# A change to a kernel

A Trainium2 kernel in Tile. Each change is traced through the code before it is run; then its result is given, and at the end why.

## The inputs

The reference program's inputs, by name, type and shape:

~~~text
x: float32 [2708, 128]
adj: float32 [2708, 2708]
L0_gnn_W: float32 [128, 128]
L0_gnn_b: float32 [128]
L1_gnn_Wq: float32 [1024, 128]
L1_gnn_Wk: float32 [1024, 128]
L1_gnn_Wv: float32 [1024, 128]
L1_gnn_Wo: float32 [128, 1024]
L2_gnn_W_n: float32 [128, 128]
L2_gnn_b_n: float32 [128]
L2_gnn_W_c: float32 [128, 128]
L2_gnn_b_c: float32 [128]
L2_gnn_gamma: float32 [128]
L2_gnn_beta: float32 [128]
L3_gnn_weight: float32 [128, 128]
L3_gnn_bias: float32 [128]
L3_gnn_w1: float32 [128, 256]
L3_gnn_b1: float32 [128]
~~~

## The kernel

This version passes the check below. Parts that the changes do not touch are left out, as marked.

~~~python
from contextlib import ExitStack
from itertools import chain
import concourse.bass as bass
import concourse.tile as tile
from concourse import mybir
from concourse.masks import make_identity
from concourse._compat import with_exitstack
FP = mybir.dt.float32
AF = mybir.ActivationFunctionType
ALU = mybir.AluOpType
AX = mybir.AxisListType
PSUM = bass.MemoryType.PSUM
DRAM = bass.MemoryType.DRAM
P = 128
BF = mybir.dt.bfloat16
BK = 512
HEAD = 8
GRP = 4
SLOT = 32
KS = 16
SEG = 5
CAND = 8 * SEG
ROOM = (16, 9, 8, 7, 7, 7, 6, 6, 6, 5, 5, 5, 5, 4, 4, 4, 4, 3, 3, 3, 2, 2)
STAY = 8
I32 = mybir.dt.int32
U32 = mybir.dt.uint32
MOST = 2.0**15
MAX_ADJ = 37
MAX_LOGIT = 0.225
C0, C1, C2, C3 = 0.99998689, 1.00002928, 0.502102, 0.16624528
F_ONE, B_ALL = 64, 5
LIN, XX, YY, XY, YYY, F_END = 1, 5, 15, 25, 41, 61
def _cuts(n, w):
    return [(s, min(w, n - s)) for s in range(0, n, w)]
# ... lines 35 to 57 left out
):
    nc = tc.nc
    N, C = x.shape
    assert C == P
    HD = wq.shape[0]
    assert HD == C * HEAD
    KC = HD // P
    NG = C // GRP
    rows = _cuts(N, P)
    NT = len(rows)
    NF = N // P
    REM = N - NF * P
    cols = _cuts(N, BK)
    NC = len(cols)
    assert NC <= 6
    assert NT == len(ROOM)
    EPS = 1e-5
    const = ctx.enter_context(tc.tile_pool(name="const", bufs=1))
    keep = ctx.enter_context(tc.tile_pool(name="keep", bufs=1))
    dram = ctx.enter_context(tc.tile_pool(name="dram", bufs=1, space=DRAM))
    ident = const.tile([P, P], FP, name="ident")
    make_identity(nc, ident)
    ones = const.tile([P, P], FP, name="ones")
    nc.gpsimd.memset(ones, 1.0)
    eps = const.tile([P, 1], FP, name="eps")
    nc.gpsimd.memset(eps, EPS)
    x_sb = keep.tile([P, NT, C], FP, name="x_sb")
    deg = keep.tile([P, NT], FP, name="deg")
    nc.gpsimd.memset(deg, 1.0)
    REC = 2 * KS + 1
    rec = keep.tile([P, NT, REC], I32, name="rec")
# ... lines 89 to 91 left out
    for t, (r0, _) in enumerate(rows):
        nc.gpsimd.iota(rec[:, t, 2 * KS :], pattern=[[0, 1]], base=r0, channel_multiplier=1)
    srt = keep.tile([P, NT, REC], I32, name="srt")
# ... lines 95 to 97 left out
    list_d = dram.tile([N, REC], I32, name="list_d")
    s_at = keep.tile([P, NT], I32, name="s_at")
    l_nbr = keep.tile([P, NT, KS], I32, name="l_nbr")
    l_val = keep.tile([P, NT, KS], FP, name="l_val")
    full = keep.tile([P, 1], FP, name="full")
    below = keep.tile([P, 2 * NT], FP, name="below")
    nc.gpsimd.memset(below, 0.0)
    ovf = keep.tile([1, 1], I32, name="ovf")
    few = keep.tile([P, 1], FP, name="few")
    flag = keep.tile([1, 2], I32, name="flag")
# ... lines 108 to 110 left out
    eighth = keep.tile([P, SEG], FP, name="eighth")
    nc.gpsimd.memset(eighth, 0.0)
    def neighbours(t, sz, a, pool, seg0, at48):
        cv = pool.tile([P, 2, CAND], FP, name="n_cv")
        ci = pool.tile([P, CAND], I32, name="n_ci")
# ... lines 116 to 122 left out
        pos = pool.tile([P, KS], I32, name="n_pos")
# ... lines 124 to 136 left out
        fl = pool.tile([P, CAND + KS], FP, name="n_fl")
# ... lines 138 to 141 left out
        hot = pool.tile([P, KS, CAND], FP, name="n_hot")
# ... lines 143 to 161 left out
        col = pool.tile([P, KS], FP, name="n_col")
        nc.vector.reduce_sum(col[:sz], hot[:sz, :, :SEG], axis=AX.X)
        nc.gpsimd.tensor_copy(nbr[:sz, t], col[:sz])
        yield
    def load_rows(eng, dst, src):
        if NF:
            eng.dma_start(dst[:, :NF], src[: NF * P].rearrange("(t p) c -> p t c", p=P))
        if REM:
            eng.dma_start(dst[:REM, NF], src[NF * P :])
    def store_rows(eng, dst, src):
        if NF:
            eng.dma_start(dst[: NF * P].rearrange("(t p) c -> p t c", p=P), src[:, :NF])
        if REM:
            eng.dma_start(dst[NF * P :], src[:REM, NF])
    load_rows(nc.sync, x_sb, x)
    pre = ExitStack()
    bp = pre.enter_context(tc.tile_pool(name="l01", bufs=1))
    hT = bp.tile([C, N], FP, name="hT")
    with ExitStack() as ph:
        lp = ph.enter_context(tc.tile_pool(name="l0", bufs=1))
        hp = ph.enter_context(tc.tile_pool(name="l0_h", bufs=3))
        np_ = ph.enter_context(tc.tile_pool(name="l0_n", bufs=2))
        ap = ph.enter_context(tc.tile_pool(name="l0_adj", bufs=4))
        tp = ph.enter_context(tc.tile_pool(name="l0_adjT", bufs=STAY))
        ps = ph.enter_context(tc.tile_pool(name="l0_ps", bufs=3, space=PSUM))
        pm = ph.enter_context(tc.tile_pool(name="l0_pm", bufs=2, space=PSUM))
        pa = ph.enter_context(tc.tile_pool(name="l0_pa", bufs=1, space=PSUM))
        def weight_turned(src, name):
            nat = ap.tile([P, KC, C], FP, name=f"{name}_nat", tag="a_nat")
            nc.sync.dma_start(nat, src.rearrange("(t p) c -> p t c", p=P))
            dst = bp.tile([P, HD], FP, name=name)
            for i0, iw in _cuts(KC, 4):
                pt = ps.tile([P, BK], FP, name="w_ps", tag="tr")
                for i in range(iw):
                    nc.tensor.transpose(pt[:, i * P : (i + 1) * P], nat[:, i0 + i], ident)
                nc.vector.tensor_copy(dst[:, i0 * P : (i0 + iw) * P], pt[:, : iw * P])
            return dst
        w0_sb = lp.tile([C, C], FP, name="w0_sb")
        nc.sync.dma_start(w0_sb, w0)
        b0_sb = lp.tile([P, C], FP, name="b0_sb")
        nc.sync.dma_start(b0_sb, b0.partition_broadcast(P))
        def rows_of_adj(t):
            r0, sz = rows[t]
            a = ap.tile([P, N], FP, name="a_nat", tag="a_nat")
            nc.sync.dma_start(a[:sz], adj[r0 : r0 + sz])
            return a
        def turned(t, a, both):
            sz = rows[t][1]
            at = tp.tile([P, NT, P], FP, name="a_tr")
            for m0, mw in _cuts(NT, 4):
                pt = ps.tile([P, 4, P], FP, name="a_ps", tag="tr")
# ... lines 213 to 224 left out
        dinv = lp.tile([P, NT], FP, name="dinv")
        fc = lp.tile([P, NT, C], FP, name="fc")
        junk = lp.tile([P, N], BF, name="junk")
        mv = lp.tile([P, NT, 2], FP, name="mv_0")
        nc.gpsimd.memset(mv, 1.0)
        with tc.manual_schedule():
# ... lines 231 to 235 left out
            for t, (_, sz) in enumerate(rows):
                st = hp.tile([P, nc.vector.BN_STATS_DIM], FP, name="ln_st")
                nc.vector.bn_stats(st[:sz], x_sb[:sz, t])
                nc.vector.bn_aggr(mv[:sz, t], st[:sz])
            rstd = lp.tile([P, NT], FP, name="rstd_0")
            nc.scalar.activation(rstd, mv[:, :, 1], AF.Sqrt, bias=eps)
            nc.vector.reciprocal(rstd, rstd)
            seg_i = lp.tile([P, SEG, 8], I32, name="seg_i")
            nc.gpsimd.iota(seg_i, pattern=[[seg_w, SEG], [0, 8]], base=0, channel_multiplier=0)
            seg0 = lp.tile([P, CAND], FP, name="seg0")
            nc.gpsimd.tensor_copy(seg0, seg_i.rearrange("p s e -> p (s e)"))
            at_i = lp.tile([P, CAND], I32, name="at_i")
            nc.gpsimd.iota(at_i, pattern=[[1, CAND]], base=0, channel_multiplier=0)
            at48 = lp.tile([P, CAND], FP, name="at48")
# ... lines 250 to 268 left out
            def normed_in(t0, tw):
                hg = hp.tile([P, 4, C], FP, name="h_1", bufs=2)
# ... lines 271 to 282 left out
                pt = ps.tile([P, BK], FP, name="ln_ps", tag="tr")
# ... lines 284 to 288 left out
                pf = ps.tile([P, 4, C], FP, name="fc_ps", tag="tr")
# ... lines 290 to 313 left out
            sums0 = [pa.tile([P, 4, C], FP, name=f"l0_s{g}") for g in range(-(-STAY // 4))]
# ... lines 315 to 363 left out
            rs1 = lp.tile([P, NT], FP, name="rs1")
            normed = []
            def normed_rows(t0, tw):
                hg = hp.tile([P, 4, C], FP, name="h_1", bufs=2)
                for t in range(t0, t0 + tw):
                    sz = rows[t][1]
                    st = hp.tile([P, nc.vector.BN_STATS_DIM], FP, name="ln_st")
# ... lines 371 to 387 left out
                pt = ps.tile([P, BK], FP, name="ln_ps", tag="tr")
# ... lines 389 to 396 left out
            def norm(n):
                for _ in range(n):
                    while normed and next(normed[0], "done") == "done":
                        normed.pop(0)
# ... lines 401 to 403 left out
            def product(t):
                sz = rows[t][1]
                at = there.pop(t)
                po = pm.tile([P, C], FP, name="l0_o", tag="mm")
                for m, (_, mz) in enumerate(rows):
                    nc.tensor.matmul(
                        po[:sz], at[:mz, m, :sz], fc[:mz, m], start=m == 0, stop=m == NT - 1
                    )
                return po
            def added(t, po):
                sz = rows[t][1]
                nc.vector.scalar_tensor_tensor(
                    x_sb[:sz, t], po[:sz], dinv[:sz, t : t + 1], x_sb[:sz, t],
                    ALU.mult, ALU.add,
                )
                if groups and sum(groups[0]) == t + 1:
                    normed.append(normed_rows(*groups.pop(0)))
            def positive(t):
                at = there.pop(t)
                for i, a in enumerate((at[:, :NF], at[:REM, NF:])):
                    n = a.shape[0]
                    nc.scalar.activation(
                        junk[:n, : a.shape[1] * P].rearrange("p (t c) -> p t c", c=P),
                        a, AF.Relu, scale=-1.0, accum_out=below[:n, 2 * t + i : 2 * t + i + 1],
                    )
            pos = {}
            positive(0)
            for t in range(STAY, NT):
# ... lines 432 to 434 left out
                sz = rows[t][1]
                if t not in early:
                    found.append([neighbours(t, sz, a, np_, seg0, at48), 0])
                    look(2)
# ... lines 439 to 458 left out
    di_d = dram.tile([N, 1], FP, name="di_d")
    di = keep.tile([P, NT, 1], FP, name="di")
# ... lines 461 to 464 left out
    VW = HEAD + 1
    QKV = 3 * HEAD + 1
    q_at, k_at, v_at = (slice(i * HEAD, (i + 1) * HEAD) for i in range(3))
    qkv_d = dram.tile([N * (P - 1) + NT * P, QKV], FP, name="qkv_d")
    o_d = dram.tile([N * P, HEAD], FP, name="o_d")
    q_n = dram.tile([NT * P, C, HEAD], FP, name="q_n")
    kv_n = dram.tile([NT * P, C, 2 * HEAD], FP, name="kv_n")
    more_n = dram.tile([NT * P, C, VW], FP, name="more_n")
    o_g = dram.tile([NG // 2, P, 2, GRP * NT * VW], FP, name="o_g")
    SHARED = 8
    WHOLE = N // NT
    LEFT = N - WHOLE * NT
    assert WHOLE < P and 0 < LEFT < NT
    USED = WHOLE + 1
    def load_group(eng, dst, g):
        for i in range(GRP):
            r0 = (g * GRP + i) * N
            eng.dma_start(
                dst[:, i].rearrange("p t k -> p (t k)"),
                qkv_d[r0 : r0 + P * NT].rearrange("(p t) k -> p (t k)", t=NT),
            )
    def store_heads(eng, h0, src):
        flat = o_d[h0 * N : (h0 + src.shape[1]) * N].rearrange("(i n) k -> i n k", n=N)
        even = WHOLE // 16 * 16
        for p0, p1, nt in ((0, even, NT), (even, WHOLE, NT), (WHOLE, WHOLE + 1, LEFT)):
            eng.dma_start(
                flat[:, p0 * NT : p0 * NT + (p1 - p0) * nt].rearrange(
                    "i (p t) k -> p i (t k)", t=nt
                ),
                src[p0:p1, :, :nt].rearrange("p i t k -> p i (t k)"),
            )
    def store_nodes(eng, dst, src):
        eng.dma_start(dst.rearrange("(p t) k -> p t k", t=NT), src)
    top = keep.tile([P, 4], FP, name="top")
    most2 = keep.tile([P, 2, C], FP, name="most2")
    x1_d = dram.tile([N, C], FP, name="x1_d")
    store_rows(nc.sync, x1_d, x_sb)
    def in_order(pool, ps):
        B = KS + 1
        cnt = pool.tile([P, NT], FP, name="s_cnt")
        on = pool.tile([P, NT, KS], FP, name="s_on")
        nc.vector.tensor_scalar(on, nval, 0.0, None, ALU.is_gt)
        nc.vector.reduce_sum(cnt, on, axis=AX.X)
        ki = pool.tile([P, B, NT], I32, name="s_ki")
        nc.gpsimd.iota(ki, pattern=[[-1, B], [0, NT]], base=KS, channel_multiplier=0)
        ui = pool.tile([P, P], I32, name="s_ui")
        nc.gpsimd.iota(ui, pattern=[[1, P]], base=0, channel_multiplier=-1)
        yield
        up = pool.tile([P, P], FP, name="s_up")
        nc.vector.tensor_copy(up, ui)
        nc.vector.tensor_scalar(up, up, 0.0, None, ALU.is_gt)
        is_in = pool.tile([P, B, NT], FP, name="s_in")
# ... lines 517 to 522 left out
        W = B * NT
        pt = ps.tile([P, BK], FP, name="s_tot", tag="tr")
        nc.tensor.matmul(pt[:, :W], ones, flat_in, start=True, stop=True)
        acc = [pool.tile([P, W], FP, name=f"s_acc{i}") for i in range(2)]
        nc.vector.memset(acc[0][:, :1], 0.0)
        nc.vector.tensor_copy(acc[0][:, 1:], pt[:, : W - 1])
        pt = ps.tile([P, BK], FP, name="s_pre", tag="tr")
        nc.tensor.matmul(pt[:, :W], up, flat_in, start=True, stop=True)
        pre = pool.tile([P, W], FP, name="s_before")
# ... lines 532 to 543 left out
        place = pool.tile([P, NT], FP, name="s_place")
# ... lines 545 to 548 left out
        yield
    def put_in_list(t):
        sz = rows[t][1]
        nc.gpsimd.indirect_dma_start(
            out=list_d,
            out_offset=bass.IndirectOffsetOnAxis(ap=s_at[:sz, t : t + 1], axis=0),
            in_=rec[:sz, t],
            in_offset=None,
        )
    W = keep.tile([P, B_ALL], FP, name="W")
    held = ctx.enter_context(tc.tile_pool(name="held", bufs=1, side="right"))
    fkp, fqp = ([held.tile([P, NT, 2, F_ONE], FP, name=f"f{e}{i}") for i in range(2)] for e in "kq")
    woT = held.tile([P, KC, C], FP, name="woT")
    wnT = held.tile([P, C], FP, name="wnT")
    wcT = held.tile([P, C], FP, name="wcT")
    w1T = held.tile([P, 2, C], FP, name="w1T")
    w3_sb = held.tile([C, C], FP, name="w3_sb")
    b3_sb = held.tile([1, C], FP, name="b3_sb")
    b1B = held.tile([P, C], FP, name="b1B")
    cb = held.tile([C, 4], FP, name="cb")
    bias, bc_sb, g_sb, be_sb = (cb[:, i : i + 1] for i in range(4))
    mv2 = held.tile([P, NT, 2], FP, name="mv2")
    nc.gpsimd.memset(mv2, 1.0)
    rs2 = held.tile([P, NT], FP, name="rs2")
    sh2 = held.tile([P, NT], FP, name="sh2")
    def late_weights(pool, psum):
        nat = pool.tile([P, 4, C], FP, name="l_nat")
# ... lines 576 to 581 left out
        wo_nat = pool.tile([P, HD], FP, name="wo_nat")
# ... lines 583 to 587 left out
        pt = psum.tile([P, 4, C], FP, name="l_tr", tag="mm")
# ... lines 589 to 595 left out
        for k0, kw in _cuts(KC, 4):
            pt = psum.tile([P, 4, C], FP, name="wo_tr", tag="mm")
# ... lines 598 to 601 left out
    def weights(pool, psum):
        r = pool.tile([1, 2, 2, F_ONE], FP, name="w_r")
        def put(row, v, o, n):
            nc.gpsimd.memset(r[:, row, :, o : o + n], v)
        def twos(row, v, o):
            put(row, 2.0 * v, o, 10)
            put(row, v, o + 3, 4)
# ... lines 609 to 632 left out
        pt = psum.tile([P, BK], FP, name="w_col", tag="mm")
# ... lines 634 to 645 left out
    early = att.enter_context(tc.tile_pool(name="early", bufs=1, side="right"))
    ps_m = att.enter_context(
        tc.tile_pool(name="l1_psm", bufs=1, space=PSUM, side="right")
    )
    D = C // 2
    NY = 2 * VW * B_ALL
    KV_BUFS = 2
    parts = [(0, NT // 2), (NT // 2, NT)]
    TM = max(b - a for a, b in parts)
    def features(mul, k, k2, f, most):
        T = k.shape[1]
        n = k.shape[0]
        gs = k[:, :, :HEAD].rearrange("p t (g e) -> p t g e", g=2)
        hs = k2[:, :, :HEAD].rearrange("p t (g e) -> p t g e", g=2)
        two = f[:, :, XX : XX + 20].rearrange("p t (g w) -> p t g w", g=2)
        yy = f[:, :, YY : YY + 10]
        def pair(e, o):
            w = 3 - e
            mul(
                two[..., o : o + w],
                gs[..., e : e + 1].to_broadcast([n, T, 2, w]),
                hs[..., e + 1 : 4],
            )
        def triple(o, left, right):
            w, v = left.shape[2], right.shape[2]
            if v == 1:
                mul(f[:, :, o : o + w], left, right.to_broadcast([n, T, w]))
            else:
                mul(
                    f[:, :, o : o + w * v].rearrange("p t (a b) -> p t a b", a=v),
                    left[:, :, None].to_broadcast([n, T, v, w]),
                    right[:, :, :, None].to_broadcast([n, T, v, w]),
                )
        def norms_of():
            n2 = early.tile([P, 2 * NT], FP, name="n2", bufs=2)
            nc.vector.tensor_reduce(n2, two[..., 3:7], axis=AX.XY, op=ALU.add)
            nc.vector.tensor_reduce(
                most, n2.rearrange("p (t i) -> p i t", i=2), axis=AX.X, op=ALU.max
            )
# ... lines 685 to 696 left out
    def prepare(g, got):
        raw = early.tile([P, GRP, NT, QKV], FP, name="raw", bufs=2)
        load_group(nc.sync, raw, g)
        for _ in range(4):
            yield
        got.append(raw)
        yield
    bqs = [early.tile([P, 2 * NT, 1 + HEAD], FP, name=f"bq{i}") for i in range(2)]
    for b in bqs:
        nc.gpsimd.memset(b, 1.0)
    wide = [early.tile([P, (TM - 1) * NY + P], FP, name=f"y{i}") for i in range(2)]
    mwp = [early.tile([P, P], FP, name=f"mw{i}") for i in range(2)]
    for b in wide + mwp:
        nc.gpsimd.memset(b, 0.0)
    def mul_v(o, x, y):
        nc.vector.tensor_tensor(o, x, y, ALU.mult)
    def mul_g(o, x, y):
        nc.gpsimd.tensor_tensor(o, x, y, ALU.mult)
    got = []
    orp = [early.tile([P, NT, GRP, VW], FP, name=f"o_raw{i}") for i in range(2)]
# ... lines 717 to 722 left out
    copied, turned_ = {}, {}
    def of_pair(d, at):
        i = 2 * (d % (GRP // 2))
        return got[d // (GRP // 2)][:, i : i + 2, :, at]
    def flat(a):
        return a.rearrange("p t i k -> p (t i) k")
    def copies(d, kq):
        nc.scalar.copy(kq[:, :, :, :HEAD].rearrange("p t i k -> p i t k"), of_pair(d, q_at))
        copied[d] = flat(kq)
    def keys(d):
        kv = early.tile([P, NT, 2, QKV - HEAD], FP, name="kv_t", bufs=KV_BUFS)
        nc.scalar.copy(kv.rearrange("p t i k -> p i t k"), of_pair(d, slice(HEAD, QKV)))
        turned_[d] = kv = flat(kv)
        fks[d] = fkp[d % 2]
        return features(mul_g, kv, kv, flat(fks[d]), most2[:, 1, 2 * d : 2 * d + 2])
    def with_values(d, h):
        t0, t1 = parts[h]
        T = 2 * (t1 - t0)
        kv = turned_[d][:, 2 * t0 : 2 * t1]
# ... lines 742 to 750 left out
    def queries(d):
        q = copied.pop(d)
        fqs[d] = fqp[d % 2]
        nc.scalar.copy(bqs[d % 2][:, :, 1:], q[:, :, :HEAD])
        return features(
            mul_v, q, bqs[d % 2][:, :, 1:], flat(fqs[d]), most2[:, 0, 2 * d : 2 * d + 2]
        )
    def moments(d, n0, n1):
        if d not in pms:
            pms[d] = ps_m.tile([P, BK], FP, name="m_ps")
# ... lines 761 to 770 left out
    def weighted(d):
        mws[d] = mwp[d % 2]
        m = pms.pop(d)
        n = VW * B_ALL
        for i in range(2):
            at = slice(i * F_ONE, i * F_ONE + F_END)
            nc.vector.tensor_tensor(
                mws[d][at, i * F_ONE : i * F_ONE + n].rearrange("p (k b) -> p k b", k=VW),
                m[at, i * n : i * n + n].rearrange("p (k b) -> p k b", k=VW),
                W[at, None].to_broadcast([F_END, VW, B_ALL]),
                ALU.mult,
            )
    FIRST = [(0, 4), (4, 8), (8, 11), (11, 17), (17, 22)]
    def opening():
# ... lines 785 to 791 left out
        def whole(part):
            for what in part.values():
                what()
                yield
        for _ in first:
# ... lines 797 to 801 left out
        copies(0, early.tile([P, NT, 2, QKV - HEAD], FP, name="kv_t", bufs=KV_BUFS))
        yield
        for _ in second:
# ... lines 805 to 814 left out
    with ExitStack() as ph:
        lp = ph.enter_context(tc.tile_pool(name="l1p", bufs=1))
        so = ph.enter_context(tc.tile_pool(name="l1p_so", bufs=1))
        op = ph.enter_context(tc.tile_pool(name="l1o", bufs=1))
        ps = ph.enter_context(tc.tile_pool(name="l1p_ps", bufs=1, space=PSUM))
        pm = ph.enter_context(tc.tile_pool(name="l1p_pm", bufs=6, space=PSUM))
        zero = lp.tile([NT * P - N, QKV], FP, name="zero")
        nc.gpsimd.memset(zero, 0.0)
        nc.sync.dma_start(qkv_d[N * P :], zero)
        HALF = C // 2
        with tc.manual_schedule():
            ots = [op.tile([P, C, QKV], FP, name=f"qkv{i}") for i in range(3)]
# ... lines 827 to 835 left out
            for t, (r0, sz) in enumerate(rows):
# ... lines 837 to 840 left out
                for i in range(3):
                    scale = (C**-0.5, 1.0, 1.0)[i]
                    for c0 in (0, HALF):
                        pq = pm.tile([P, BK], FP, name="qkv_ps", tag="mm")
# ... lines 845 to 868 left out
    held2 = ctx.enter_context(tc.tile_pool(name="held2", bufs=1, reuse_waits="tile"))
    nkv = [held2.tile([P, NT, C], FP, name=f"n_kv{i}") for i in range(2)]
# ... lines 871 to 874 left out
    def rows_of_adj2(i):
        t = in_turn[i]
        r0, sz = rows[t]
        natural[t] = four[i % 4]
        nc.sync.dma_start(natural[t][:sz], adj[r0 : r0 + sz])
    def measured(t):
        sz = rows[t][1]
        st = held2.tile([P, nc.vector.BN_STATS_DIM], FP, name="st2", bufs=3)
        nc.vector.bn_stats(st[:sz], x_sb[:sz, t])
        nc.vector.bn_aggr(mv2[:sz, t], st[:sz])
    def normed2(t0, t1):
# ... lines 886 to 891 left out
        for t in range(t0, t1):
# ... lines 893 to 897 left out
            yield
    def turned2(t0, t1, pt, copy):
        s0 = rows[t0][0]
        w = rows[t1 - 1][0] + rows[t1 - 1][1] - s0
        for t in range(t0, t1):
            sz = rows[t][1]
            o = (t - t0) * P
            nc.tensor.transpose(pt[:, o : o + sz], h2[:sz, t], ident[:sz, :sz])
        copy(hT2[:, s0 : s0 + w], pt[:, :w])
    turning, adding, known = [], [], []
    def project_out(both, turn_bank, sum_bank, woT, t):
        r0, sz = rows[t]
        nat, oT = both
        nc.sync.dma_start(
            nat[:sz], o_d[r0 * P : (r0 + sz) * P].rearrange("(p c) k -> p (c k)", c=P)
# ... lines 913 to 924 left out
        for j in range(KC // 4):
            nc.scalar.copy(
                oT[:, 4 * j : 4 * j + 4, :sz],
                pt[:, j].rearrange("p (k c) -> p k c", k=4)[:, :, :sz],
# ... lines 929 to 946 left out
    LOAD, SOON = 4, 1
    with ExitStack() as ph:
        lp = ph.enter_context(tc.tile_pool(name="l1_c", bufs=1, reuse_waits="tile"))
        big = ph.enter_context(tc.tile_pool(name="l1_big", bufs=5, reuse_waits="tile"))
        tm = ph.enter_context(tc.tile_pool(name="l1_tm", bufs=2, reuse_waits="tile"))
        sm = ph.enter_context(tc.tile_pool(name="l1_sm", bufs=2, reuse_waits="tile"))
        ftp = ph.enter_context(tc.tile_pool(name="l1_ft", bufs=2, reuse_waits="tile"))
        ps_t = ph.enter_context(tc.tile_pool(name="l1_pst", bufs=1, space=PSUM, reuse_waits="tile"))
        ps_g = ph.enter_context(tc.tile_pool(name="l1_psg", bufs=2, space=PSUM, reuse_waits="tile"))
        ps_v = ph.enter_context(tc.tile_pool(name="l1_psv", bufs=1, space=PSUM, reuse_waits="tile"))
        ps_q = ph.enter_context(tc.tile_pool(name="l1_psq", bufs=1, space=PSUM, reuse_waits="tile"))
        ps_c = ph.enter_context(tc.tile_pool(name="l1_psc", bufs=1, space=PSUM, reuse_waits="tile"))
        cw = s_val
        def sums(g, ro):
            nc.sync.dma_start(o_g[g // 2][:, g % 2], ro.rearrange("p t i k -> p (t i k)"))
        served = []
        def by_node():
            raws, loaded = {}, []
            def load():
                if own:
                    j = own.pop(0)
                    raws[j] = big.tile([P, GRP, NT, QKV], FP, name="n_raw", tag="big")
                    load_group(nc.sync, raws[j], j)
            own = list(range(SHARED, NG))
            todo = own[:]
            for _ in range(2):
                load()
                yield
            first, placed = 0, 0
            while todo or first < SHARED:
                pair = (first, first + 1)
                if first < SHARED and (not todo or len(got) == first + 2):
                    while len(got) < first + 2:
                        yield
                    first += 2
                else:
                    pair = (todo.pop(0), todo.pop(0))
                kv = nkv[pair[0] // 2 % 2].rearrange(
                    "p t (j i e k) -> p t j i e k", j=2, i=GRP, e=2
                )
                qn = big.tile([P, NT, 2, GRP, HEAD], FP, name="n_q", tag="big")
                for j in pair:
                    if j >= SHARED:
                        load()
                    raw = raws.pop(j) if j >= SHARED else got[j]
                    for dst, src in (
                        (kv[:, :, j % 2, :, 0], k_at),
                        (kv[:, :, j % 2, :, 1], v_at),
                        (qn[:, :, j % 2], q_at),
                    ):
                        nc.scalar.copy(dst, raw[:, :, :, src].rearrange("p i t k -> p t i k"))
                        yield
                        yield
                    if placed < NT:
                        put_in_list(placed)
                        placed += 1
                if pair[0] < SHARED:
                    served.append(pair)
                hs = slice(pair[0] * GRP, (pair[1] + 1) * GRP)
                store_nodes(
                    nc.sync,
                    kv_n[:, hs].rearrange("n i k -> n (i k)"),
                    kv.rearrange("p t j i e k -> p t (j i e k)"),
                )
                store_nodes(
                    nc.sync,
                    q_n[:, hs].rearrange("n i k -> n (i k)"),
                    qn.rearrange("p t j i k -> p t (j i k)"),
                )
            yield
        def sorted_rows():
            load_rows(nc.sync, srt, list_d)
            for _ in range(4):
                yield
            four_ = big.tile([P, 4, NT, KS], FP, name="s_four", tag="big")
            over, num, own_v, same = (four_[:, i] for i in range(4))
            nc.gpsimd.memset(over, 0.0)
            for t, room in enumerate(ROOM):
                c0 = min(room, KS - 1)
                nc.gpsimd.tensor_copy(over[:, t, c0:], s_val[:, t, c0:])
            yield
            own_n = sm.tile([P, NT, 1], FP, name="s_own", bufs=1)
            nc.gpsimd.tensor_copy(num, s_nbr)
            nc.gpsimd.tensor_copy(own_n, s_row)
            for _ in range(4):
                yield
            nc.vector.tensor_tensor(
                same, num, own_n.to_broadcast([P, NT, KS]), ALU.is_equal
            )
            nc.vector.tensor_scalar(l_val, s_val, 0.0, None, ALU.is_gt)
            nc.vector.tensor_tensor(same, same, l_val, ALU.mult)
            yield
            nc.vector.tensor_tensor(own_v, same, s_val, ALU.mult)
            nc.vector.tensor_tensor(l_val, s_val, own_v, ALU.subtract)
            nc.gpsimd.tensor_tensor(
                own_v[:, :, 1:],
                same[:, :, 1:],
                s_val[:, :, 0:1].to_broadcast([P, NT, KS - 1]),
                ALU.mult,
            )
            none = sm.tile([P, NT], FP, name="s_none", bufs=1)
            nc.vector.reduce_sum(none, same, axis=AX.X)
            nc.vector.tensor_scalar(none, none, 0.0, None, ALU.is_equal)
            nc.vector.tensor_tensor(over[:, :, 0], none, s_val[:, :, 0], ALU.mult)
            yield
            nc.gpsimd.tensor_tensor(
                l_val[:, :, 1:], l_val[:, :, 1:], own_v[:, :, 1:], ALU.add
            )
            nc.gpsimd.tensor_tensor(own_v, same, s_val, ALU.mult)
            nc.vector.reduce_sum(l_val[:, :, 0], own_v, axis=AX.X)
            yield
            nc.vector.tensor_tensor(
                own_v, num[:, :, 0:1].to_broadcast([P, NT, KS]), num, ALU.subtract
            )
            nc.vector.tensor_tensor(own_v, own_v, same, ALU.mult)
            yield
            nc.vector.tensor_tensor(num, num, own_v, ALU.add)
            nc.vector.tensor_scalar(num, num, 2.0, 1.0, ALU.mult, ALU.add)
            nc.vector.tensor_copy(l_nbr, num)
            yield
            nc.vector.tensor_reduce(
                full, over.rearrange("p t k -> p (t k)"), axis=AX.X, op=ALU.max
            )
            yield
        S = 1
        def from_neighbours():
# ... lines 1073 to 1078 left out
            c_two = ps_c.tile([P, 2, S, C], FP, name="c_c")
            done = []
            def load(b):
                t, s0, w = todo[b]
                r0, sz = rows[t]
                if s0 == 0:
                    qs[t] = tm.tile([P, C, HEAD], FP, name="c_q", tag="c_q")
                    nc.gpsimd.indirect_dma_start(
                        out=qs[t][:sz].rearrange("p c k -> p (c k)"),
                        out_offset=None,
                        in_=q_n.rearrange("n c k -> n (c k)"),
                        in_offset=bass.IndirectOffsetOnAxis(ap=s_row[:sz, t], axis=0),
                    )
                kvs[b] = big.tile([P, S, C, 2, HEAD], FP, name="c_kv", tag="big")
                for e in range(w):
                    nc.gpsimd.indirect_dma_start(
                        out=kvs[b][:sz, e].rearrange("p c e k -> p (c e k)"),
                        out_offset=None,
                        in_=kv_n.rearrange("n c k -> n (c k)"),
                        in_offset=bass.IndirectOffsetOnAxis(
                            ap=s_nbr[:sz, t, s0 + e : s0 + e + 1], axis=0
                        ),
                    )
            vs, ready = {}, []
            def logits(b):
                t, s0, w = todo[b]
                sz = rows[t][1]
                k = kvs[b][:sz, 0, :, 0]
                nc.gpsimd.tensor_tensor(k, k, qs[t][:sz], ALU.mult)
            def summed(b):
                t, s0, w = todo[b]
                sz = rows[t][1]
                cs[b] = c_two[:, b % 2, 0]
                nc.vector.reduce_sum(cs[b][:sz], kvs[b][:sz, 0, :, 0], axis=AX.X)
            def weigh(b):
                t, s0, w = todo[b]
                sz = rows[t][1]
                c = cs[b][:sz]
                nc.scalar.activation(c, c, AF.Exp)
                nc.scalar.activation(c, c, AF.Copy, scale=cw[:sz, t, s0 : s0 + 1])
                if s0 == 0:
                    dens[t] = sm.tile([P, C], FP, name="c_den")
                    nc.scalar.copy(dens[t][:sz], c)
            def values(b):
# ... lines 1123 to 1125 left out
                vs[b] = z = tm.tile([P, 2, BK // HEAD, HEAD], FP, name="c_v", tag="c_v")
# ... lines 1127 to 1135 left out
            def added(b):
# ... lines 1137 to 1139 left out
                if s0 == 0:
                    accs[t] = ps_v.tile([P, 2, BK], FP, name="v_ps")
# ... lines 1142 to 1164 left out
            def store():
                while ready:
                    t, acc = ready.pop()
                    sz = rows[t][1]
                    nc.gpsimd.indirect_dma_start(
                        out=more_n.rearrange("n c k -> n (c k)"),
                        out_offset=bass.IndirectOffsetOnAxis(ap=s_row[:sz, t], axis=0),
                        in_=acc[:sz].rearrange("p c k -> p (c k)"),
                        in_offset=None,
                    )
            load(0)
            if REM:
                none = tm.tile([P, C // 2 * VW], FP, name="none", tag="c_v")
# ... lines 1178 to 1185 left out
            M = len(todo)
# ... lines 1187 to 1210 left out
        def unit_of(g):
            return g // 2 if g < NG - 2 else g - NG // 2 + 1
        NU = unit_of(NG - 1) + 1
        def normalise(u):
# ... lines 1215 to 1218 left out
            if two:
                ro, co = (
                    big.tile([P, NT * nh * VW], FP, name=f"r_{e}", tag="big") for e in "oc"
                )
            else:
                both = big.tile([P, 2, NT * nh * VW], FP, name="r_both", tag="big")
# ... lines 1225 to 1243 left out
            rs = sm.tile([P, NT * GRP * 2], FP, name="r_rs")[:, : NT * nh]
# ... lines 1245 to 1259 left out
        def faster():
            pace[0] = 4.0
            yield
# ... lines 1263 to 1282 left out
        def normalising():
            while groups and all(t in known for t in range(*groups[0])):
                g = groups.pop(0)
                norms.append(normed2(*g))
                to_turn.append(g)
            if norms and next(norms[0], "done") == "done":
                norms.pop(0)
# ... lines 1290 to 1292 left out
        HOLD = 10**6
        def turn_bank():
            return ps_v.tile([P, 2, BK], FP, name="v_ps")
        def sum_bank():
            return ps_c.tile([P, 2, S, C], FP, name="c_c")[:, 0, 0]
        def projected(t, ring):
            nat, oT = (tm.tile([P, HD], FP, name="o_nat", tag=ring) for _ in range(2))
            both = nat, oT.rearrange("p (k c) -> p k c", k=KC)
            yield from project_out(both, turn_bank, sum_bank, woT, t)
# ... lines 1302 to 1320 left out
        def step(n, summed):
# ... lines 1322 to 1326 left out
            wait = next(entry[0], None)
            if wait is None:
                entry[3] = False
                under_way.remove(entry)
# ... lines 1331 to 1336 left out
        def run(gen):
            for _ in gen:
                pass
        chunks = [(0, 4), (4, 4), (8, 3), (11, 4), (15, 4), (19, 3)]
        assert sum(n for _, n in chunks) == NT
        NCH = len(chunks)
        def turn(d, c):
            t0, n = chunks[c]
            pt = ps_t.tile([P, 4, P], FP, name="f_ps", tag="tr")
            for m in range(n):
                nc.tensor.transpose(
                    pt[:, m, :USED], fqs[d][:USED, t0 + m].rearrange("p i f -> p (i f)"), ident[:USED, :USED]
                )
            fts[d, c] = ftp.tile([P, 4, P], FP, name="fT")
            nc.scalar.copy(fts[d, c][:, :n, :USED], pt[:, :n, :USED])
        def evaluate(d, c):
# ... lines 1353 to 1356 left out
            pg = ps_g.tile([P, 4, P], FP, name="g_ps")
# ... lines 1358 to 1366 left out
            z = tm.tile([P, 8, VW, B_ALL], FP, name="z")
# ... lines 1368 to 1381 left out
        def bounds():
# ... lines 1383 to 1386 left out
            low = sm.tile([P, 1], FP, name="low")
# ... lines 1388 to 1394 left out
            p2 = sm.tile([C, 2], FP, name="p2")
            for e in (1, 0):
                pt = ps_q.tile([P, NT, 2, HEAD + 1], FP, name="kq_ps").rearrange("p t i k -> p (t i k)")
# ... lines 1398 to 1402 left out
            pt = ps_q.tile([P, NT, 2, HEAD + 1], FP, name="kq_ps").rearrange("p t i k -> p (t i k)")
            nc.tensor.transpose(pt[:4, :P], top, ident)
            t4 = sm.tile([4, 1], FP, name="top4")
            nc.vector.tensor_reduce(t4, pt[:4, :P], axis=AX.X, op=ALU.max)
            yield
            pt = ps_q.tile([P, NT, 2, HEAD + 1], FP, name="kq_ps").rearrange("p t i k -> p (t i k)")
            nc.tensor.transpose(pt[:1, :4], t4, ident[:4, :4])
            bnd = sm.tile([1, 6], FP, name="bound")
# ... lines 1411 to 1423 left out
            pt = ps_q.tile([P, NT, 2, HEAD + 1], FP, name="kq_ps").rearrange("p t i k -> p (t i k)")
# ... lines 1425 to 1432 left out
        with tc.manual_schedule():
# ... lines 1434 to 1436 left out
            PG = GRP // 2
            turns_q = (("p0", "p1", "p2"), ("lin", "xy"), ("t0", "t1"), ("t2", "n"))
            turns_k = (("sq", "lin", "p0", "p1", "p2"), ("xy",), ("t0",), ("t1", "t2", "n"))
            for d in range(D):
                asked, keyed = {}, {}
                for c in range(NCH):
# ... lines 1443 to 1448 left out
                    if d + 1 < D and c == 0:
                        copies(d + 1, ps_q.tile([P, NT, 2, HEAD + 1], FP, name="kq_ps"))
# ... lines 1451 to 1500 left out
            while beside or under_way:
                if to_turn:
                    turned2(*to_turn.pop(0), ps_g.tile([P, BK], FP, name="g_ps"), copies_by[0])
# ... lines 1504 to 1508 left out
            for g in to_turn:
                turned2(*g, ps_g.tile([P, BK], FP, name="g_ps"), nc.scalar.copy)
    att.close()
    tab_d = dram.tile([N + 1, 4 * C], FP, name="tab_d")
    half_rows = tab_d.rearrange("n (e c) -> (n e) c", e=2)
    with ExitStack() as ph:
        with ExitStack() as gh:
            gp = gh.enter_context(tc.tile_pool(name="l1g", bufs=1))
            gw = gh.enter_context(tc.tile_pool(name="l1g_w", bufs=2))
            g_l = gh.enter_context(tc.tile_pool(name="l1g_l", bufs=1, space=PSUM))
            g_t = gh.enter_context(tc.tile_pool(name="l1g_t", bufs=1, space=PSUM))
            g_o = gh.enter_context(tc.tile_pool(name="l1g_o", bufs=1, space=PSUM))
            once = nc.values_load(flag[:, 0:1], min_val=0, max_val=1)
            with tc.For_i(0, once):
                with tc.For_i(0, C) as d:
                    nat = []
                    for at in (q_at, k_at, slice(2 * HEAD, QKV)):
                        a = gp.tile([P, NT, at.stop - at.start], FP, name=f"g_nat{len(nat)}")
# ... lines 1527 to 1529 left out
                    kT = gp.tile([HEAD, N], FP, name="g_kT")
                    for t, (r0, sz) in enumerate(rows):
                        pt = g_t.tile([P, BK], FP, name="g_tr", tag="tr")
                        nc.tensor.transpose(pt[:HEAD, :sz], k[:sz, t], ident[:sz, :sz])
                        nc.vector.tensor_copy(kT[:, r0 : r0 + sz], pt[:HEAD, :sz])
                    o = gp.tile([P, NT, HEAD], FP, name="g_o")
                    for t, (r0, sz) in enumerate(rows):
                        an = gw.tile([P, N], FP, name="g_adj")
                        nc.sync.dma_start(an[:sz], adj[r0 : r0 + sz])
                        pt = g_t.tile([P, BK], FP, name="g_tr", tag="tr")
                        nc.tensor.transpose(pt[:HEAD, :sz], q[:sz, t], ident[:sz, :sz])
                        qT = gw.tile([HEAD, P], FP, name="g_qT")
                        nc.vector.tensor_copy(qT[:, :sz], pt[:HEAD, :sz])
                        pl = g_l.tile([P, 2, BK], FP, name="g_l")
# ... lines 1544 to 1555 left out
                        mx = gw.tile([P, 1], FP, name="g_mx")
# ... lines 1557 to 1559 left out
                        po = g_o.tile([P, VW], FP, name="g_acc")
                        for m, (m0, mz) in enumerate(rows):
                            pt = g_t.tile([P, BK], FP, name="g_tr", tag="tr")
# ... lines 1563 to 1565 left out
                            pT = gw.tile([P, P], FP, name="g_pT")
# ... lines 1567 to 1570 left out
                        rs = gw.tile([P, 1], FP, name="g_rs")
# ... lines 1572 to 1575 left out
                for t in range(NT):
                    if t in final:
                        continue
                    both = (
                        gw.tile([P, HD], FP, name="g_on"),
                        gw.tile([P, KC, C], FP, name="g_oT"),
                    )
                    for _ in project_out(
                        both,
                        lambda: g_l.tile([P, 2, BK], FP, name="g_l"),
                        lambda: g_o.tile([P, C], FP, name="g_out", tag="g_acc"),
# ... lines 1587 to 1590 left out
                for t in range(0, final[0], 4):
# ... lines 1592 to 1594 left out
                    turned2(t, t1, g_t.tile([P, BK], FP, name="g_tr", tag="tr"), nc.scalar.copy)
        lp = ph.enter_context(tc.tile_pool(name="l2", bufs=1, reuse_waits="tile"))
        np_ = ph.enter_context(tc.tile_pool(name="l2_o", bufs=1, reuse_waits="tile"))
        ps = ph.enter_context(
            tc.tile_pool(name="l2_ps", bufs=2, space=PSUM, reuse_waits="tile")
        )
        def last_rows():
            nats = []
            for t in final:
                r0, sz = rows[t]
                nat = np_.tile([P, HD], FP, name=f"o_nat{t}")
# ... lines 1606 to 1610 left out
            for t, nat in zip(final, nats):
                sz = rows[t][1]
                oT = np_.tile([P, KC, C], FP, name=f"o_T{t}")
                for j in range(0, KC, 4):
                    pt = ps.tile([P, 4, P], FP, name="o_tr", tag="tr")
# ... lines 1616 to 1621 left out
                po = ps.tile([P, BK], FP, name="o_ps", tag="tr")
# ... lines 1623 to 1630 left out
            turned2(final[0], NT, ps.tile([P, BK], FP, name="ln_ps", tag="tr"), nc.vector.tensor_copy)
        diB = lp.tile([P, N], FP, name="diB")
        ag = lp.tile([C, N], FP, name="ag")
        y = lp.tile([C, N], FP, name="y2")
        st = lp.tile([C, NC, nc.vector.BN_STATS_DIM], FP, name="bn_st")
        with tc.tile_pool(name="l2_pa", bufs=1, space=PSUM) as pa, tc.manual_schedule():
            pgs = [pa.tile([C, BK], FP, name=f"pg{c}") for c in range(NC)]
# ... lines 1638 to 1673 left out
        mv = lp.tile([C, 2], FP, name="bn_mv")
        nc.vector.bn_aggr(mv, st.rearrange("p c k -> p (c k)"))
        rstd = lp.tile([C, 1], FP, name="bn_rstd")
        nc.scalar.activation(rstd, mv[:, 1:2], AF.Sqrt, bias=eps)
        nc.vector.reciprocal(rstd, rstd)
        shift = lp.tile([C, 1], FP, name="shift")
# ... lines 1680 to 1682 left out
        with tc.tile_pool(name="l3_g4", bufs=NC) as g4, tc.tile_pool(
            name="l3_ln", bufs=2, space=PSUM
        ) as p_ln, tc.tile_pool(name="l3_ab", bufs=2, space=PSUM) as p_ab, tc.manual_schedule():
            z1 = g4.tile([1, 4 * C], FP, name="tab_z", bufs=1)
            nc.vector.memset(z1, 0.0)
            nc.sync.dma_start(tab_d[N : N + 1], z1)
            mvs = [g4.tile([P, 4, 2], FP, name="mv3") for _ in range(NC)]
            for m in mvs:
                nc.gpsimd.memset(m, 1.0)
            def column(c):
# ... lines 1693 to 1702 left out
                pt = ps.tile([P, 4, C], FP, name="y_tr", tag="tr")
# ... lines 1704 to 1708 left out
                tab = g4.tile([P, 4, 4, C], FP, name="tab4")
                for a, b, sz in parts:
                    nc.vector.tensor_tensor(xg[:sz, a:b], xg[:sz, a:b], pt[:sz, a:b], ALU.add)
                st3 = g4.tile([P, 4, nc.vector.BN_STATS_DIM], FP, name="st3")
# ... lines 1713 to 1718 left out
                rs3 = g4.tile([P, 4], FP, name="rs3")
# ... lines 1720 to 1732 left out
                pt = p_ln.tile([P, BK], FP, name="ln_ps", tag="tr")
# ... lines 1734 to 1737 left out
                hT3 = g4.tile([C, BK], FP, name="hT3", bufs=3)
                nc.scalar.copy(hT3[:, :cw], pt[:, :cw])
                yield
                pw = p_ab.tile([P, 4, 2, C], FP, name="ab_ps")
# ... lines 1742 to 1768 left out
            while going or todo:
                if todo:
                    going.append(column(todo.pop(0)))
                going = [g for g in going if next(g, "done") != "done"]
    def gather(dst, src, idx):
        nc.gpsimd.indirect_dma_start(
            out=dst,
            out_offset=None,
            in_=src,
            in_offset=bass.IndirectOffsetOnAxis(ap=idx, axis=0),
        )
    def gating(pool, g, own, sz, k):
        z = pool.tile([P, KS, C], FP, name="z")[:, :k]
        nc.vector.tensor_tensor(
            z[:sz], g[:sz, :, :C], own[:sz, None].to_broadcast([sz, k, C]), ALU.add
        )
        nc.scalar.activation(z[:sz], z[:sz], AF.Sigmoid)
        return z
    def weighing(pool, g, z, sz, val, k):
        c = pool.tile([P, KS], FP, name="c")[:, :k]
        nc.vector.reduce_sum(c[:sz], z[:sz], axis=AX.X)
        nc.vector.tensor_tensor(c[:sz], c[:sz], val[:sz], ALU.mult)
        nc.vector.tensor_tensor(
            z[:sz], g[:sz, :, C:], c[:sz, :, None].to_broadcast([sz, k, C]), ALU.mult
        )
        return z
    nc.vector.tensor_scalar_mul(l_val, l_val, few)
    with ExitStack() as ph, tc.manual_schedule():
        gp = ph.enter_context(tc.tile_pool(name="l3_g", bufs=4, reuse_waits="tile"))
        zp = ph.enter_context(tc.tile_pool(name="l3_z", bufs=2, reuse_waits="tile"))
        sm = ph.enter_context(tc.tile_pool(name="l3_sm", bufs=3))
        op = ph.enter_context(tc.tile_pool(name="l3_o", bufs=6))
        ps = ph.enter_context(tc.tile_pool(name="l3_ps", bufs=3, space=PSUM))
        pm = ph.enter_context(tc.tile_pool(name="l3_pm", bufs=3, space=PSUM))
        gs, zs, ots = {}, {}, {}
        def gathers(t):
            sz, k = rows[t][1], ROOM[t]
            gs[t] = g = gp.tile([P, KS + 1, 2 * C], FP, name="g")
            gather(g[:sz, :2].rearrange("p e c -> p (e c)"), tab_d, s_row[:sz, t])
            for i in range(1, k):
                gather(g[:sz, i + 1], half_rows, l_nbr[:sz, t, i : i + 1])
        def weighed(t):
            sz, k = rows[t][1], ROOM[t]
            g = gs[t]
            z = gating(zp, g[:, 1 : k + 1], g[:, 0, C:], sz, k)
            yield
            zs[t] = weighing(zp, g[:, 1 : k + 1], z, sz, l_val[:, t, :k], k)
            yield
        def projected(t):
            sz, k = rows[t][1], ROOM[t]
            z = zs.pop(t)
            pu = ps.tile([C, P], FP, name="sup_ps")
# ... lines 1821 to 1825 left out
            su = sm.tile([C, P], FP, name="sup")
            nc.scalar.copy(su[:, :sz], pu[:, :sz])
            po = pm.tile([P, C], FP, name="l3_o")
# ... lines 1829 to 1831 left out
            ots[t] = ot = op.tile([P, C], FP, name="o3")
            nc.vector.tensor_tensor(ot[:sz], gs.pop(t)[:sz, 0, :C], po[:sz], ALU.add)
            yield
        def scatter(t):
            sz = rows[t][1]
            nc.gpsimd.indirect_dma_start(
                out=out,
                out_offset=bass.IndirectOffsetOnAxis(ap=s_row[:sz, t], axis=0),
                in_=ots.pop(t)[:sz],
                in_offset=None,
            )
# ... lines 1843 to 1851 left out
    with tc.tile_pool(name="l3_more", bufs=2) as mp, tc.tile_pool(
        name="l3_once", bufs=1
    ) as m1, tc.tile_pool(name="l3_mps", bufs=1, space=PSUM) as ps:
        revj = m1.tile([P, N], FP, name="revj")
        last = m1.tile([P, NT], FP, name="last")
        count = m1.tile([P, NT], FP, name="count")
        adj_flat = adj.rearrange("n m -> (n m)").rearrange("(e o) -> e o", o=1)
        more = m1.tile([P, NT, C], FP, name="more")
        bn = m1.tile([P, NT, C], FP, name="bn")
        with tc.For_i(0, nc.values_load(ovf, min_val=0, max_val=1)):
# ... lines 1862 to 1866 left out
            ri = mp.tile([P, N], I32, name="key")
            nc.gpsimd.iota(ri, pattern=[[-1, N]], base=N, channel_multiplier=0)
            nc.vector.tensor_copy(revj, ri)
            for t, (r0, sz) in enumerate(rows):
                key = mp.tile([P, N], FP, name="key")
# ... lines 1872 to 1874 left out
            most = mp.tile([P, 1], FP, name="most")
            nc.vector.tensor_reduce(most, count, axis=AX.X, op=ALU.max)
            pt = ps.tile([P, BK], FP, name="most_ps", tag="most_ps")
            nc.tensor.transpose(pt[:1, :P], most, ident)
            n_f = mp.tile([1, 1], FP, name="n_f")
            nc.vector.tensor_reduce(n_f, pt[:1, :P], axis=AX.X, op=ALU.max)
            nc.vector.tensor_scalar_add(n_f, n_f, 7.0)
            n_i = mp.tile([1, 1], I32, name="n_i")
# ... lines 1883 to 1885 left out
            with tc.For_i(0, rounds):
                for t, (r0, sz) in enumerate(rows):
                    key = mp.tile([P, N], FP, name="key")
# ... lines 1889 to 1895 left out
                    m = mp.tile([P, 8], FP, name="key_m")
                    nc.vector.max(m[:sz], key[:sz])
                    nc.vector.tensor_copy(last[:sz, t : t + 1], m[:sz, 7:8])
                    f = mp.tile([P, 8], FP, name="col_f")
                    idx = mp.tile([P, 8], I32, name="idx")
                    ent = mp.tile([P, 8], I32, name="ent")
                    val = mp.tile([P, 8], FP, name="val")
                    nc.vector.tensor_scalar(f[:sz], m[:sz], -1.0, float(N), ALU.mult, ALU.add)
                    nc.vector.tensor_scalar(idx[:sz], f[:sz], 2.0, 1.0, ALU.mult, ALU.add)
                    row = mp.tile([P, 1], I32, name="row_i")
                    nc.gpsimd.iota(row, pattern=[[0, 1]], base=r0, channel_multiplier=1)
                    base = mp.tile([P, 1], FP, name="row_f")
# ... lines 1908 to 1922 left out
                    g = mp.tile([P, 8, 2 * C], FP, name="g")
# ... lines 1924 to 1926 left out
                    e = mp.tile([P, C], FP, name="extra")
# ... lines 1928 to 1931 left out
            for t, (r0, sz) in enumerate(rows):
                pt = ps.tile([P, BK], FP, name="more_ps", tag="most_ps")
                nc.tensor.transpose(pt[:, :sz], more[:sz, t], ident[:sz, :sz])
                mT = mp.tile([C, P], FP, name="more_T")
                nc.vector.tensor_copy(mT[:, :sz], pt[:, :sz])
                pt = ps.tile([P, BK], FP, name="more_ps", tag="most_ps")
# ... lines 1938 to 1940 left out
_INS = [
# ... lines 1942 to 1945 left out
def kernel(**inputs):
# ... lines 1947 to 1953 left out
    for name in _INS:
        a = _np.ascontiguousarray(inputs[name])
        arrays[f"in_{name}_dram"] = a
        args.append(
            nc.dram_tensor(
# ... lines 1959 to 1961 left out
    args.append(
        nc.dram_tensor("out_0_dram", inputs["x"].shape, FP, kind="ExternalOutput").ap()
# ... lines 1964 to 1969 left out
~~~

## The check

Each version is built for the chip and then run in the instruction-level simulator with its race detector on. The run must end, and the outputs must be finite and agree with the reference within bounds. A version can fail by a data race, a semaphore race, a deadlock, NaN or inf, wrong values, a read of memory that it has not written, or a refusal by the build. The simulator fills memory that was never written with NaN and refuses most reads of bytes that still belong to an earlier tile. Tile gives a tile its slot at its first write; tiles of one tag take their slots in the order in which the code first writes them, while other ready work may be reordered; a deadlock over slots is found when the kernel is built. The race detector takes semaphore waits and drains, with what follows from them, as order. Queue order serves between TensorE's matmuls and transposes, except in the row-tile case below; on another engine it does not order a compute instruction's write after an earlier compute instruction's read, whatever the distance. It also counts as data races, when nothing orders them, two engines on one PSUM bank and 32-partition quadrant, reads included; two matmuls from different row tiles of one tiling mode into one bank and quadrant; and two Pool instructions in which different Q7 cores both read or both write the same 16 partitions, the cores being counted from each operand's start partition. A wait on an engine's compute instruction covers its earlier compute instructions. Most reads of SBUF or PSUM bytes last written under another tensor's name are refused, padding included.

## Change 1, to the kernel above

~~~diff
--- before.py
+++ after.py
@@ -985,33 +985,37 @@
                     "p t (j i e k) -> p t j i e k", j=2, i=GRP, e=2
                 )
                 qn = big.tile([P, NT, 2, GRP, HEAD], FP, name="n_q", tag="big")
-                for j in pair:
-                    if j >= SHARED:
-                        load()
-                    raw = raws.pop(j) if j >= SHARED else got[j]
-                    for dst, src in (
-                        (kv[:, :, j % 2, :, 0], k_at),
-                        (kv[:, :, j % 2, :, 1], v_at),
-                        (qn[:, :, j % 2], q_at),
-                    ):
-                        nc.scalar.copy(dst, raw[:, :, :, src].rearrange("p i t k -> p t i k"))
+                if pair[0] >= SHARED:
+                    load()
+                    load()
+                both = [raws.pop(j) if j >= SHARED else got[j] for j in pair]
+                hs = slice(pair[0] * GRP, (pair[1] + 1) * GRP)
+                for dst, at in (
+                    (qn, q_at),
+                    (kv[:, :, :, :, 0], k_at),
+                    (kv[:, :, :, :, 1], v_at),
+                ):
+                    for j, raw in enumerate(both):
+                        nc.scalar.copy(
+                            dst[:, :, j], raw[:, :, :, at].rearrange("p i t k -> p t i k")
+                        )
                         yield
                         yield
-                    if placed < NT:
+                    if placed < NT and at is not v_at:
                         put_in_list(placed)
                         placed += 1
+                    if at is q_at:
+                        store_nodes(
+                            nc.sync,
+                            q_n[:, hs].rearrange("n i k -> n (i k)"),
+                            qn.rearrange("p t j i k -> p t (j i k)"),
+                        )
                 if pair[0] < SHARED:
                     served.append(pair)
-                hs = slice(pair[0] * GRP, (pair[1] + 1) * GRP)
                 store_nodes(
                     nc.sync,
                     kv_n[:, hs].rearrange("n i k -> n (i k)"),
                     kv.rearrange("p t j i e k -> p t (j i e k)"),
-                )
-                store_nodes(
-                    nc.sync,
-                    q_n[:, hs].rearrange("n i k -> n (i k)"),
-                    qn.rearrange("p t j i k -> p t (j i k)"),
                 )
             yield
         def sorted_rows():
~~~

### Trace

1. The diff, hunk by hunk (one hunk, inside `by_node`).
 - Loads: one `load()` per group becomes two `load()` calls at the head of a pair from `todo`. This touches tag "big" (5 slots) and the sync queue.
 - `both = [raws.pop(j) ... else got[j] ...]` takes both source tiles at once.
 - Copies: the order k, v, q per group becomes q for both groups, then k, then v. This touches `qn`, `nkv` and the ACT queue.
 - `put_in_list` moves to after the q copies and after the k copies.
 - The `q_n` store moves ahead of the k copies, and the `kv_n` store is now last.

2. Shapes and indices. `kv` has the dims p t j i e k, so `kv[:, :, :, :, 0]` is p t j i k and `dst[:, :, j]` is p t i k, [128, 22, 4, 8]. `qn` is `[P, NT, 2, GRP, HEAD]`, so `qn[:, :, j]` is also [128, 22, 4, 8]. The source `raw[:, :, :, at]` is [128, 4, 22, 8], rearranged to p t i k. All agree. The enumerate index is 0 or 1. Pairs are (0,1), ..., (30,31), so the old `j % 2` gave the same values. The k slot is still e = 0 and v is e = 1. ACT copies SBUF to SBUF in fp32 with three free dims, as the old operands did. This closes.

3. Completeness of the stored tiles. Before `store_nodes(... q_n ...)` both trips of the inner loop with `at is q_at` have run, so `qn[:, :, 0]` and `qn[:, :, 1]` are written: 2*4*8 = 64 values per t, all of `qn`. Before the `kv_n` store the k and v trips have run for j = 0 and 1, giving 2*4*2*8 = 128 values per t, all of `nkv[...]`. The store is now under `if at is q_at`. The tuple holds the very slice object `q_at`, so the identity test is true exactly once per pair. `hs` is now set before its first use. No unwritten byte is stored.

4. Loads against pops. `own` and `todo` are both 8..31, 24 groups. Two prefetches bring 8 and 9. Pair (8,9) loads 10 and 11 and pops 8 and 9. Pair (18,19) loads 20 and 21 and pops 18 and 19. Pair (28,29) loads 30 and 31. Pair (30,31) finds `own` empty, loads nothing and pops 30 and 31. A `got` pair has `pair[0] < 8`, loads nothing and pops nothing, as before. Every pop finds its key.

5. Do five slots of "big" suffice? First trip: raw8 and raw9 are prefetched, raw10 and raw11 come next, then `qn` at its first copy. That is 4 + 1 = 5 live tiles of 5. The old order held 4: raw8 is finished before raw11 is loaded.
 Second trip, pair (10,11): at the load of raw12, raw8 and raw9 have had their last reader (the v copies) earlier in the code, and the old `qn` its only reader, the `q_n` store. The live tiles are raw10 and raw11, so raw12 and raw13 fit, and the new `qn` is the fifth. A middle trip, (20,21), is the same with 20, 21, 22, 23 and `qn`. The last holds raw30, raw31 and `qn`.
 With a `got` pair in between: two prefetched raws plus a `qn`, three. That `qn` is read only by a store already written in the code before the next loads.
 Every slot wait points to an instruction earlier in the code, so `by_node` by itself has no cycle, though it leaves no spare slot.

6. Can another user of "big" be live during `by_node`? The other users are `s_four`, `c_kv`, and `r_o`/`r_c` or `r_both`.
 - `from_neighbours` gathers whole rows of `q_n` and `kv_n`, all channels, so it must follow every pair.
 - `normalise` is partly left out. `store()` fills `more_n`, and the tiles `r_o` and `r_c` suggest `normalise` reads it, which would put it after `from_neighbours`.
 - `sorted_rows` needs only the 22 `put_in_list` calls, done after pair 11 of 16. If it ran beside the later pairs, `s_four` would be a sixth live tile and the build would find a deadlock.
 The lines that start these generators are left out (`step` in part), so their order is not printed. `sorted_rows` precedes the gathers in the code and feeds `from_neighbours`, and `chain` is imported, which fits one generator after the other. This remains the open risk; nothing printed shows the overlap.

7. The sync queue. Per pair it now carries load, load, store q, store kv. The loads wait for slots freed by the previous pair's ACT copies and q store. Those ACT copies wait on their own raws, loaded one pair earlier, and on the previous readers of `nkv` and `qn`. Nothing waits on a later sync entry. The Trainium skill's DMA page says a DMA's data has landed only at the full semaphore count and that queue order does not replace it. The waits for `raw` → copy and copy → store are generated from the tile accesses, so the moved q store waits for both q copies.

8. Slot reuse of `qn`. The next `qn` or a raw may take its slot only once the q store has finished reading. The release depends on all accessors, the store's completion included. Moving the store earlier only shortens that lifetime.

9. `nkv` reuse. `nkv[pair[0] // 2 % 2]` may be the same buffer for two successive pairs when a `got` pair cuts in. The new k copy would then overwrite bytes that the previous `kv_n` store reads. That is a tracked write after read on a tile of `held2`; the copy waits for the store's completion. The copy comes after four yields now, so it can only be later relative to that store.

10. The `raw` tiles of `early` (bufs=2) behind `got`. `got[first]` is now read until the v copies, longer than before. Group `first + 2` takes its slot. Could it be loaded before those reads are in the code? `served.append(pair)` still follows all six copies, per pair, and `by_node` itself expects `len(got) == first + 2`, which fits a gate on `served`. The gate's reader is left out. The signal keeps its meaning: both groups fully read. The yields also match: six copies with two yields each, 12 per pair, before and after.

11. `put_in_list`. Old: after yields 6 and 12 of a pair. New: after 4 and 8, because `at is not v_at` admits q and k. Two per pair gives 22 after 11 pairs, all rows placed. The first call reads `s_at` and `rec`, both in `keep`. `in_order` is left out in part; it takes a pool and a PSUM pool as arguments and is defined ahead of the l1p phase, whose `ps` and `lp` would fit. If it runs there, `s_at` is complete before `by_node` starts, and moving two yields earlier changes nothing. Rows of `list_d` stay distinct per call.

12. Race detector. ACT reads of `got` tiles run beside Pool and Vector work that also reads copies of them; reads against reads by two different engines in SBUF are no race. No PSUM bank and no TensorE instruction is touched. The added Pool neighbours are the same indirect DMAs.

13. Weighing. Indices, completeness, the load count and the yield count all close. The riskiest point is the fifth live tile of tag "big" (`qn` beside four raws). It closes inside `by_node` because raws j and j+1 have their last read, and `qn` its store, before the next pair's loads. It would fail, as a deadlock, only if `sorted_rows` overlapped the later pairs, which no printed line shows. The forecast is a pass, with deadlock as the main alternative.

Verdict before the run: it passes the check (chance of passing: 81 in 100).

### Result

The version passed the check.

## Why change 1 passed

A near version deadlocked:

~~~text
DeadlockException: Deadlock detected!
Tile f_ps_3873 (needed by I-3874, InstMatmult from kernel.py::1346) is waiting for a slot of tag 'tr' of pool 'l1_pst' (bufs=1); all of that tag's slots are held by f_ps_3834.
Tile n_q_3819 (needed by I-3830, InstTensorCopy from kernel.py::994) is waiting for a slot of tag 'big' of pool 'l1_big' (bufs=5); all of that tag's slots are held by n_raw_3568, n_raw_3601, n_raw_3606, n_raw_3820, n_raw_3825.
If the tiles on a line above must be live at the same time, raise bufs= for their tag or give some of them another tag.
  line 1964, in kernel: with _tile.TileContext(nc) as tc:
~~~

From that version to this one:

~~~diff
--- before.py
+++ after.py
@@ -472,5 +472,5 @@
     more_n = dram.tile([NT * P, C, VW], FP, name="more_n")
     o_g = dram.tile([NG // 2, P, 2, GRP * NT * VW], FP, name="o_g")
-    SHARED = 10
+    SHARED = 8
     WHOLE = N // NT
     LEFT = N - WHOLE * NT
@@ -970,5 +970,5 @@
             own = list(range(SHARED, NG))
             todo = own[:]
-            for _ in range(3):
+            for _ in range(2):
                 load()
                 yield
@@ -990,5 +990,10 @@
                     load()
                 both = [raws.pop(j) if j >= SHARED else got[j] for j in pair]
-                for dst, at in ((qn, q_at), (kv[:, :, :, :, 0], k_at), (kv[:, :, :, :, 1], v_at)):
+                hs = slice(pair[0] * GRP, (pair[1] + 1) * GRP)
+                for dst, at in (
+                    (qn, q_at),
+                    (kv[:, :, :, :, 0], k_at),
+                    (kv[:, :, :, :, 1], v_at),
+                ):
                     for j, raw in enumerate(both):
                         nc.scalar.copy(
@@ -996,20 +1001,20 @@
                         )
                         yield
-                        if placed < NT and not placed > pair[1]:
-                            put_in_list(placed)
-                            placed += 1
                         yield
+                    if placed < NT and at is not v_at:
+                        put_in_list(placed)
+                        placed += 1
+                    if at is q_at:
+                        store_nodes(
+                            nc.sync,
+                            q_n[:, hs].rearrange("n i k -> n (i k)"),
+                            qn.rearrange("p t j i k -> p t (j i k)"),
+                        )
                 if pair[0] < SHARED:
                     served.append(pair)
-                hs = slice(pair[0] * GRP, (pair[1] + 1) * GRP)
                 store_nodes(
                     nc.sync,
                     kv_n[:, hs].rearrange("n i k -> n (i k)"),
                     kv.rearrange("p t j i e k -> p t (j i e k)"),
-                )
-                store_nodes(
-                    nc.sync,
-                    q_n[:, hs].rearrange("n i k -> n (i k)"),
-                    qn.rearrange("p t j i k -> p t (j i k)"),
                 )
             yield
~~~

The place that could break most easily is tag "big" of pool `l1_big`, with `bufs=5`. Each pair from `todo` now keeps two groups' tiles live at once through `both`, and two `load()` calls run before the first copy. The line that keeps the count within five is `for _ in range(2):`, the prefetch. With `own` and `todo` starting at `SHARED`, the first pair from `todo` holds two prefetched raws, two newly loaded raws and `qn`: 2 + 2 + 1 = 5. Before the next pair loads, its predecessor's raws have had their last copies and `qn` its store in the code, so each later pair needs at most 2 + 2 + 1.

The near version had `for _ in range(3):` with the same two loads before the copies: 3 + 2 = 5 raws, and `qn` was the sixth tile. Its message shows exactly that: `n_q_3819`, needed by I-3830, waits while five `n_raw` tiles hold every slot of tag 'big'. Those raws can only be released by copies that come with or after the blocked `qn` copy. The line about `f_ps_3873` on tag 'tr' is likely a consequence, since other work shares the queues behind the blocked copy. The rule, that a tile takes a slot at its first write and five slots must cover the live tiles, comes from the check's text and the message.

On a chip. No chip run of this version is shown, and a pass in the simulator leaves that open.

The trace in hindsight. The forecast was right. Step 5 decided it, with the count 4 + 1 = 5 and its remark that no slot is spare; the near version's sixth tile confirms that count. The number in "The old order held 4" stands too: the old code first wrote `qn` in the third copy, with raw8, raw9 and raw10 live, and raw8 had its last copy before raw11 was loaded. The pass shows that the deadlock over `s_four` which step 6 left open does not occur. Steps 6, 10 and 11 rested on left-out lines.

To carry over. When a change makes a loop hold two loaded tiles at once, add prefetched, newly loaded and output tiles of the tag at the first write of the output, and compare the sum with `bufs`; the prefetch count is part of that sum.
